# A change to a kernel

A Trainium2 kernel in Tile for eight cores. Each change is traced through the code before it is run; then its result is given, and at the end why.

## The inputs

From the reference program:

~~~python
kernel_name = 'mk_seq_postln_d1_jaxref_r4_8566f2'
~~~

The reference program's inputs, by name, type and shape, before any split over the cores:

~~~text
L0_attn_q: bfloat16 [4, 2048, 256]
L0_attn_in_proj_weight: bfloat16 [768, 256]
L0_attn_in_proj_bias: bfloat16 [768]
L0_attn_out_w: bfloat16 [256, 256]
L0_attn_out_b: bfloat16 [256]
L0_attn_rel_pe: bfloat16 [129, 16]
L0_ffn_Wr: bfloat16 [8, 256]
L0_ffn_Wqkv: bfloat16 [8, 256, 384]
L0_ffn_Wo: bfloat16 [8, 128, 256]
~~~

## The kernel

This version passes the check below. Parts that the changes do not touch are left out, as marked.

~~~python
import numpy as np
import ml_dtypes
import concourse.bass as bass
import concourse.tile as tile
from concourse import mybir
from concourse.kernels.custom_comms.mesh import (
    tile_mesh_allgather_device,
    tile_mesh_alltoall_device,
)
F32 = mybir.dt.float32
F16 = mybir.dt.float16
BF = mybir.dt.bfloat16
ACTF = mybir.ActivationFunctionType
OP = mybir.AluOpType
AX = mybir.AxisListType
GROUPS = [list(range(8))]
NB = 4
L = 2048
E = 256
PITCH = 384
# ... lines 21 to 26 left out
def _host_constants():
    bf = ml_dtypes.bfloat16
    c = {}
    c["identb"] = np.eye(128, dtype=np.float32).astype(bf)
    c["nidentb"] = (-np.eye(128, dtype=np.float32)).astype(bf)
    c["identf"] = np.eye(128, dtype=np.float32)
    c["ident64"] = np.concatenate([np.eye(64)] * 2, 0).astype(np.float16)
    c["trib"] = np.triu(np.ones((128, 128), np.float32), 1).astype(bf)
    place = np.zeros((32, 2, 128), np.float32)
    psel = np.zeros((128, 64), np.float16)
    dmask = np.zeros((32, 2), np.float32)
    col = np.zeros((128, 2), np.float32)
    for r in range(32):
        for t in range(2):
            place[r, 0, 64 * t + r] = 1.0
            place[r, 1, 64 * t + 32 + r] = 0.25
            psel[64 * t + r, 32 * t + r] = 1.0
        dmask[r, r // 16] = 0.25
    for h in range(2):
        col[64 * h + 16 : 64 * h + 32, 0] = 1.0
    col[:, 1] = np.arange(128)
    c["place"] = place
    c["psel"] = psel
    c["dmask"] = dmask
    c["cols"] = col
    c["iota256"] = np.tile(np.arange(256, dtype=np.float32), (128, 1)).astype(bf)
    inv = 1.0 / 10000.0 ** (np.arange(32, dtype=np.float64) * 2.0 / 64)
    pos = np.arange(L).reshape(16, 128).T
    ang = (pos[..., None].astype(np.float32) * inv.astype(np.float32)).astype(np.float64)
    c["rope"] = np.concatenate([np.cos(ang), np.sin(ang)], -1).astype(np.float32).astype(bf)
    i = np.arange(128)
    c["causal"] = np.where(i[:, None] >= i[None], 0.0, -1e30).astype(np.float32)
# ... lines 59 to 64 stand in the diff
    def setup(self):
        tc, nc, ins = self.tc, self.nc, self.ins
        cp = self.cp
# ... lines 68 to 87 stand in the diff
            nc.sync.dma_start(out=brow[:], in_=ib[bass.ds(pid * 32, 32), :])
# ... lines 89 to 101 stand in the diff
        self.W = cp.tile([128, 2, 96], BF, name="W")
        pv = self.psm("pv", BF)
        for j in range(2):
            for i, sec in enumerate((1, 0, 2)):
                nc.tensor.transpose(pv[:, 96 * j + 32 * i : 96 * j + 32 * i + 32], wrow[:, sec, 128 * j : 128 * j + 128], self.identb[0:32, 0:32])
        pv3 = pv[:, 0:192].rearrange("p (j c) -> p j c", j=2)
        nc.vector.tensor_copy(out=self.W[:], in_=pv3)
        nc.vector.tensor_scalar(out=self.W[:, :, 32:64], in0=pv3[:, :, 32:64], scalar1=0.25, scalar2=None, op0=OP.mult)
        drep = self.sp.tile([128, 2, 64], F32, name="drep")
        nc.vector.memset(drep[:], 0.0)
        nc.vector.tensor_tensor(
            out=drep[:, :, 0:48].rearrange("p h (b d) -> p h b d", b=3),
            in0=rel[:].unsqueeze(1).unsqueeze(1).broadcast_to([128, 2, 3, 16]),
            in1=r0b[:].unsqueeze(1).unsqueeze(1).broadcast_to([128, 2, 3, 16]),
# ... lines 116 to 122 stand in the diff
        nc.vector.tensor_tensor(out=self.T[:], in0=pt[:, 0:128], in1=th[:], op=OP.subtract)
        delta = self.sp.tile([32, 1], F32, name="delta")
# ... lines 125 to 131 stand in the diff
        nc.vector.tensor_copy(out=bfl[:], in_=brow[:])
        pw = self.psm("pw")
        for j in range(2):
            nc.tensor.matmul(pw[:, 2 * j : 2 * j + 2], wf[:, 128 * j : 128 * j + 128], dm[:, 0, 0:2], start=(j == 0), stop=True, skip_group_check=True)
        self.WC = cp.tile([128, 2, 2, 32], BF, name="WC")
        nc.vector.memset(self.WC[:], 0.0)
        pw3 = pw[:, 0:4].rearrange("p (j c) -> p j c", j=2)
        nc.vector.tensor_copy(out=self.WC[:, 0, :, 0:2], in_=pw3)
        nc.vector.tensor_tensor(out=self.WC[:, 1, :, 0:2], in0=pw3, in1=self.WC[:, 0, :, 0:2], op=OP.subtract)
        r0rep = self.sp.tile([1, 2, 64], F32, name="r0rep")
        nc.vector.memset(r0rep[:], 0.0)
        nc.vector.tensor_copy(
            out=r0rep[:, :, 0:32].rearrange("p t (h d) -> p t h d", h=2),
            in_=r0b[0:1, :].unsqueeze(1).unsqueeze(1).broadcast_to([1, 2, 2, 16]))
        r0f = r0rep[:].rearrange("p h d -> p (h d)")
        pb = self.psm("pb")
        nc.tensor.matmul(pb[:, 0:1], place[:, 0, :], bfl[:, 1:2], start=True, stop=False, skip_group_check=True)
        nc.tensor.matmul(pb[:, 0:1], place[:, 1, :], bfl[:, 0:1], start=False, stop=False, skip_group_check=True)
        nc.tensor.matmul(pb[:, 0:1], r0f, ones1[:, 0:1], start=False, stop=True, skip_group_check=True)
        nc.tensor.matmul(pb[:, 1:2], r0f, ones1[:, 0:1], start=False, stop=True, skip_group_check=True)
        nc.tensor.matmul(pb[:, 2:3], dm[:].rearrange("p r c -> p (r c)"), bfl[:, 0:1], start=False, stop=True, skip_group_check=True)
        bq2 = self.sp.tile([1, 2, 32], F32, name="bq2")
        nc.vector.tensor_scalar(out=bq2[:, 0, :], in0=brow2[:, 0, :], scalar1=0.25, scalar2=None, op0=OP.mult)
        nc.vector.tensor_copy(out=bq2[:, 1, :], in_=brow2[:, 2, :])
        nc.tensor.matmul(pb[:, 64:128], ones1[:], bq2[:].rearrange("p a b -> p (a b)"), start=False, stop=True, skip_group_check=True)
        self.bias = cp.tile([128, 3], F32, name="bias")
        nc.vector.tensor_copy(out=self.bias[:], in_=pb[:, 0:3])
# ... lines 159 to 168 stand in the diff
        self.KTb = [cp.tile([128, L], F16, name=f"KT{i}") for i in range(2)]
        self.QTb = [cp.tile([128, L], F16, name=f"QT{i}") for i in range(2)]
        for t in self.KTb:
            nc.gpsimd.memset(t[:], 1.0)
        for t in self.QTb:
            nc.gpsimd.memset(t[:], 0.0)
        self.VT = [cp.tile([128, 16, 2, 33], F16, name=f"VT{i}") for i in range(2)]
        for t in self.VT:
            nc.gpsimd.memset(t[:], 1.0)
        self.cc = cc
        self.load = load
# ... lines 180 to 190 stand in the diff
        self.iotap = cp.tile([128, 2], F32, name="iotap")
        nc.vector.tensor_copy(out=self.iotap[:, 0:1], in_=self.cols[:, 1:2])
        nc.vector.tensor_scalar(out=self.iotap[:, 1:2], in0=self.cols[:, 1:2], scalar1=128.0, scalar2=None, op0=OP.add)
        self.onesb = cp.tile([128, 128], BF, name="onesb")
        nc.vector.memset(self.onesb[:], 1.0)
        self.nhalf = cp.tile([128, 1], F32, name="nhalf")
        nc.vector.memset(self.nhalf[:], -0.5)
        ow = self.sp.tile([128, 2, E], BF, name="ow")
        nc.sync.dma_start(out=ow[:], in_=ins["L0_attn_out_w"].rearrange("(a p) e -> p a e", p=128))
# ... lines 200 to 206 stand in the diff
        nc.sync.dma_start(out=obr[:], in_=ins["L0_attn_out_b"][:].unsqueeze(0))
        self.obr = obr
        wr = self.sp.tile([8, E], BF, name="wr")
        nc.sync.dma_start(out=wr[:], in_=ins["L0_ffn_Wr"][:, :])
        wrf = self.sp.tile([8, E], F32, name="wrf")
        nc.vector.tensor_copy(out=wrf[:], in_=wr[:])
        pr = self.psm("pr")
        for j in range(2):
            nc.tensor.transpose(pr[:, 8 * j : 8 * j + 8], wrf[:, 128 * j : 128 * j + 128], self.identf[0:8, 0:8])
        self.WR = cp.tile([128, 2, 8], F32, name="WR")
        nc.vector.tensor_copy(out=self.WR[:], in_=pr[:, 0:16].rearrange("p (j c) -> p j c", j=2))
        sq = self.sp.tile([128, 2, 8], F32, name="sq")
        nc.vector.tensor_tensor(out=sq[:], in0=self.WR[:], in1=self.WR[:], op=OP.mult)
        onesf = self.sp.tile([128, 128], F32, name="onesf")
# ... lines 221 to 224 left out
        n8 = self.sp.tile([128, 8], F32, name="n8")
        nc.vector.tensor_tensor(out=n8[:], in0=pn[:, 0:8], in1=self.emask[:], op=OP.mult)
        n1 = self.sp.tile([128, 1], F32, name="n1")
        nc.vector.tensor_reduce(out=n1[:], in_=n8[:], op=OP.add, axis=AX.X)
        half = self.sp.tile([128, 1], F32, name="half")
        nc.vector.memset(half[:], 0.5)
        bnd = self.sp.tile([128, 1], F32, name="bnd")
        nc.gpsimd.tensor_tensor(out=bnd[:], in0=n1[:], in1=half[:], op=OP.pow)
        self.lo0 = cp.tile([128, 1], F32, name="lo0")
        nc.vector.tensor_scalar(out=self.lo0[:], in0=bnd[:], scalar1=-16.2, scalar2=-1e-6, op0=OP.mult, op1=OP.add)
        self.steps = []
        self.iw = []
        for k in range(6):
# ... lines 238 to 244 stand in the diff
        nc.vector.tensor_scalar(out=self.th0[:], in0=self.iw[0][:], scalar1=self.lo0[:], scalar2=None, op0=OP.add)
        self.wqkv = cp.tile([128, 2, 384], BF, name="wqkv")
# ... lines 247 to 269 stand in the diff
                    nc.vector.tensor_copy(out=xT[:, j, 1024 * i : 1024 * i + 1024], in_=p[:])
# ... lines 271 to 294 stand in the diff
            e1 = self.wp.tile([128, 512], F16, name="e1", tag="e1", bufs=1)
            nc.vector.tensor_tensor(out=e1[:], in0=H[:, 0:512], in1=H[:, 512:1024], op=op)
            nc.vector.tensor_tensor(out=e1[:, 0:256], in0=e1[:, 0:256], in1=e1[:, 256:512], op=op)
            nc.vector.tensor_tensor(out=e1[:, 0:128], in0=e1[:, 0:128], in1=e1[:, 128:256], op=op)
            e2 = self.wp.tile([128, 1], F32, name="e2", tag="e2")
            nc.vector.tensor_reduce(out=e2[:], in_=e1[:, 0:128], op=op, axis=AX.X)
            nc.vector.tensor_tensor(out=ext[:, i : i + 1], in0=e2[:], in1=self.bias[:, 1:2], op=OP.subtract)
# ... lines 302 to 308 stand in the diff
        for i, op in enumerate((OP.max, OP.min)):
            nc.vector.tensor_tensor(out=exb[:, i, :], in0=pe[:, 64 * i : 64 * i + 32], in1=ex2[:, i, :], op=op)
        yield
        VT = self.VT[b % 2]
        mexp = self.mexp[b % 2]
        for i in range(2):
            p = self.psm("pqv")
            for t in range(8):
                for j in range(2):
                    nc.tensor.matmul(p[:, 64 * t : 64 * t + 64], xT[:, j, 1024 * i + 128 * t : 1024 * i + 128 * t + 128], self.W[:, j, 32:96],
                                     start=(t == 0 and j == 0), stop=(j == 1), skip_group_check=True)
            qv = self.wp.tile([128, 8, 64], F32, name="qv", tag="qv", bufs=1)
            nc.vector.tensor_tensor(out=qv[:], in0=p[:].rearrange("p (t c) -> p t c", t=8), in1=self.bqv[:].unsqueeze(1).broadcast_to([128, 8, 64]), op=OP.add)
            yield
# ... lines 323 to 325 left out
            nc.vector.tensor_tensor(out=vs[:, :, :, 16:32], in0=vv, in1=vs[:, :, :, 0:16], op=OP.subtract)
            g1 = self.wp.tile([128, 8, 32], F32, name="g1", tag="g1", bufs=1)
            g2 = self.wp.tile([128, 8, 32], F32, name="g2", tag="g2", bufs=1)
            nc.vector.tensor_tensor(out=g1[:], in0=qv[:, :, 0:32], in1=exb[:, 0:1, :].broadcast_to([128, 8, 32]), op=OP.mult)
            nc.vector.tensor_tensor(out=g2[:], in0=qv[:, :, 0:32], in1=exb[:, 1:2, :].broadcast_to([128, 8, 32]), op=OP.mult)
# ... lines 331 to 333 left out
            nc.vector.tensor_scalar(out=mexp[:, 8 * i : 8 * i + 8, 2:4], in0=gm[:], scalar1=1.0, scalar2=4.5, op0=OP.add, op1=OP.max)
            yield
        p = self.psm("pq")
        for j in range(2):
            for i in range(2):
                for r in range(4):
                    nc.tensor.matmul(p[32 * r : 32 * r + 32, :], self.WC[:, i, j, :], xT[:, j, 512 * r : 512 * r + 512],
# ... lines 341 to 370 stand in the diff
                else:
                    r32 = self.wp.tile([128, 4, 128], F32, name="r32", tag="r32")
# ... lines 373 to 387 stand in the diff
        KT, QT, C = self.KT[b], self.QT[b], self.C[b]
        S = self.pst.tile([128, 2, 512], F32, name="S", tag="S")
        bound = min(max(128 * k - 64 - 512 * m, 0), 512)
        ks = slice(128 * k, 128 * k + 128)
        mms = []
        if bound > 0:
            mms.append((slice(0, bound), 64))
        if bound < 512:
            mms.append((slice(bound, 512), 62))
        for x, (sl, rows) in enumerate(mms):
            for h in range(2):
                nc.tensor.matmul(S[:, h, sl], KT[64 * h : 64 * h + rows, ks], QT[64 * h : 64 * h + rows, 512 * m + sl.start : 512 * m + sl.stop],
                                 start=(x == 0), stop=True, skip_group_check=True)
# ... lines 401 to 410 stand in the diff
        return P
    def values(self, b, m, k, P, first, last):
        nc = self.nc
        VT = self.VT[b % 2]
        if first:
            self.acc = [self.pa.tile([128, 512], F32, name=f"acc{r}", tag=f"acc{r}") for r in range(2)]
        for h in range(2):
            for qb in range(4):
                for r in range(2):
                    c0 = (qb * 2 + h) * 33
                    nc.tensor.matmul(self.acc[r][:, c0 : c0 + 33], P[64 * r : 64 * r + 64, 512 * h + 128 * qb : 512 * h + 128 * qb + 128],
                                     VT[64 * r : 64 * r + 64, k, h, :], start=(first and h == 0 and qb == 0), stop=True, skip_group_check=True)
        if not last:
# ... lines 424 to 430 left out
        nc.vector.tensor_tensor(out=t1[:].rearrange("p a b c -> p (a b c)"), in0=self.acc[1][:, 0:264], in1=t0[:], op=OP.add)
        rl = self.wp.tile([128, 4, 2, 1], F32, name="rl", tag="rl")
        nc.vector.reciprocal(out=rl[:], in_=t1[:, :, :, 32:33])
        nc.vector.tensor_tensor(out=t1[:, :, :, 0:16], in0=t1[:, :, :, 0:16], in1=t1[:, :, :, 16:32], op=OP.add)
        so = 4 * (m % 2)
        nc.vector.tensor_tensor(out=osend[:, so : so + 4, :].rearrange("p a (h d) -> p a h d", h=2), in0=t1[:, :, :, 0:16],
                                in1=rl[:].broadcast_to([128, 4, 2, 16]), op=OP.mult)
    def main(self):
        pend = []
        for b in range(NB):
            n = 0
            for m in range(4):
                bandk = [k for k in range(16) if 4 * m - 1 <= k <= 4 * m + 4]
                order = [k for k in range(16) if k not in bandk] + bandk
                for i, k in enumerate(order):
# ... lines 446 to 452 left out
                    pend.append((b, m, k, P, i == 0, i == 15))
                    yield b, n, done
# ... lines 455 to 457 left out
    def layernorm(self, y, out):
# ... lines 459 to 464 left out
        nc.vector.tensor_scalar(out=ve[:], in0=mv[:, 1:2], scalar1=1e-5, scalar2=None, op0=OP.add)
        rs = wp.tile([128, 1], F32, name="bnrs", tag="bnrs")
        nc.gpsimd.tensor_tensor(out=rs[:], in0=ve[:], in1=self.nhalf[:], op=OP.pow)
        nc.vector.tensor_scalar(out=out, in0=y, scalar1=mv[:, 0:1], scalar2=rs[:], op0=OP.subtract, op1=OP.mult)
    def post_x(self, b, a):
        nc, tc, fp, wp = self.nc, self.tc, self.fp, self.wp
        orecv = fp.tile([128, 8, 32], F32, name="orecv", tag="orecv")
        tile_mesh_alltoall_device(tc, orecv[:], self.osend[b, a][:], replica_groups=GROUPS)
        x0 = fp.tile([128, E], BF, name="x0", tag="x0")
        src = self.ins["L0_attn_q"][b].rearrange("(r p) e -> r p e", p=128)
        nc.sync.dma_start(out=x0[:], in_=src[bass.ds(self.pid + 8 * a, 1)].rearrange("o p e -> (o p) e"))
        for _ in range(DELAY):
# ... lines 477 to 483 stand in the diff
        nc.vector.tensor_tensor(out=ol[:], in0=p[:, 0:256], in1=oh[:], op=OP.subtract)
        yield
        p = self.psm("pj")
        for i, o in enumerate((oh, ol)):
            for j in range(2):
                nc.tensor.matmul(p[:, 0:256], o[:, 128 * j : 128 * j + 128], self.OW[:, j, :], start=(i == 0 and j == 0), stop=False)
        nc.tensor.matmul(p[:, 0:256], self.onesb[0:1, :], self.obr[:], start=False, stop=True)
        y = wp.tile([128, E], F32, name="y", tag="y")
        nc.vector.tensor_tensor(out=y[:], in0=p[:, 0:256], in1=x0[:], op=OP.add)
        x = fp.tile([128, E], F32, name="xown", tag="xown", bufs=4)
        self.layernorm(y[:], x[:])
        self.xown[b, a] = x
# ... lines 496 to 502 stand in the diff
        nc.vector.tensor_copy(out=snd[:, 0:128].bitcast(BF), in_=x[:])
        yield
        p = self.psm("plg")
        for j in range(2):
            nc.tensor.matmul(p[:, 0:8], xf[:, 128 * j : 128 * j + 128], self.WR[:, j, :], start=(j == 0), stop=(j == 1))
        nc.vector.tensor_copy(out=snd[:, 128:136], in_=p[:, 0:8])
        xall = fp.tile([128, 8, 136], F32, name="xall", tag="xall")
        tile_mesh_allgather_device(tc, xall[:], snd[:], "R p f -> S p R f", replica_groups=GROUPS)
        self.xall[b, a] = xall
        for _ in range(DELAY if a else 1):
            yield
    def post_f(self, b):
        nc, tc, fp, wp = self.nc, self.tc, self.fp, self.wp
        xall = [self.xall[b, a] for a in range(2)]
        last = b == NB - 1
        lg = wp.tile([128, 16, 8], F32, name="lg", tag="lg")
        for a in range(2):
            nc.vector.tensor_tensor(out=lg[:, 8 * a : 8 * a + 8, :], in0=xall[a][:, :, 128:136],
                                    in1=self.emask[:].unsqueeze(1).broadcast_to([128, 8, 8]), op=OP.mult)
        v = wp.tile([128, 16], F32, name="v", tag="v")
        nc.vector.tensor_reduce(out=v[:], in_=lg[:], op=OP.add, axis=AX.X)
        lo, th = self.lo0, self.th0
        for k in range(6):
            ge = wp.tile([128, 15, 16], F32, name="ge", tag="ge")
            nc.vector.tensor_tensor(out=ge[:], in0=v[:].unsqueeze(1).broadcast_to([128, 15, 16]), in1=th[:].unsqueeze(2).broadcast_to([128, 15, 16]), op=OP.is_ge)
            ct = wp.tile([128, 15], BF, name="ct", tag="ct")
            with nc.allow_low_precision(reason="counts up to 16 are exact"):
                nc.vector.tensor_reduce(out=ct[:], in_=ge[:], op=OP.add, axis=AX.X)
            yield
            yield
            p = self.psm("pct")
            nc.tensor.matmul(p[:, 0:15], self.onesb[:], ct[:], start=True, stop=True)
            if k < 5:
                nxt = wp.tile([128, 15], F32, name="nxt", tag="nxt")
                nc.vector.tensor_scalar(out=nxt[:], in0=self.iw[k + 1][:], scalar1=lo[:], scalar2=None, op0=OP.add)
            ok = wp.tile([128, 15], F32, name="ok", tag="ok")
            n = wp.tile([128, 1], F32, name="nok", tag="nok")
            nc.vector.tensor_scalar(out=ok[:], in0=p[:, 0:15], scalar1=256.0, scalar2=0.0, op0=OP.is_ge, op1=OP.add, accum_out=n[:])
            if k < 5:
                th = wp.tile([128, 15], F32, name="thr", tag="thr")
                nc.vector.scalar_tensor_tensor(out=th[:], in0=n[:].broadcast_to([128, 15]), scalar=self.steps[k][:], in1=nxt[:], op0=OP.mult, op1=OP.add)
            lo2 = wp.tile([128, 1], F32, name="lo", tag="lo")
            nc.vector.scalar_tensor_tensor(out=lo2[:], in0=n[:], scalar=self.steps[k][:], in1=lo[:], op0=OP.mult, op1=OP.add)
            lo = lo2
        sel = wp.tile([128, 16], BF, name="sel", tag="sel")
        nc.vector.tensor_scalar(out=sel[:], in0=v[:], scalar1=lo[:], scalar2=None, op0=OP.is_ge)
        inc = wp.tile([128, 16], F32, name="inc", tag="inc")
        nc.vector.tensor_tensor_scan(out=inc[:], data0=self.onesf16[:], data1=sel[:], initial=0.0, op0=OP.mult, op1=OP.add)
        exc = wp.tile([128, 16], BF, name="exc", tag="exc")
# ... lines 552 to 558 stand in the diff
        nc.vector.tensor_scalar(out=sl[:], in0=sl[:], scalar1=-1.0, scalar2=None, op0=OP.add)
        slb = fp.tile([128, 8, 2], BF, name="slb", tag="slb")
        nc.vector.tensor_copy(out=slb[:], in_=sl[:].rearrange("p (a r) -> p r a", a=2))
        slr = fp.tile([128, 8, 2], BF, name="slr", tag="slr")
        tile_mesh_alltoall_device(tc, slr[:], slb[:], replica_groups=GROUPS)
        yield
        rg = wp.tile([128, 16, 2], BF, name="rg", tag="rg")
        nc.vector.tensor_copy(out=rg[:, :, 0], in_=v[:])
# ... lines 567 to 573 stand in the diff
            for _ in range(4):
                yield
        p = self.psm("pxg")
        for q in range(16):
            for j in range(2):
                nc.tensor.matmul(p[:, 256 * j : 256 * j + 256], xall[q // 8][:, q % 8, 64 * j : 64 * j + 64].bitcast(BF), Sel[:, q, :],
                                 start=(q == 0 and j == 0), stop=(q == 15), skip_group_check=True)
            if q % 4 == 3 and q < 15 and not last:
                yield
        XgT = fp.tile([128, 2, 256], BF, name="XgT", tag="XgT")
        nc.vector.tensor_copy(out=XgT[:], in_=p[:].rearrange("p (j c) -> p j c", j=2))
        yield
        p = self.psm("prg")
        first = True
        for s in range(2):
            for q in range(16):
                nc.tensor.matmul(p[:, 128 * s : 128 * s + 64], Sel[:, q, 128 * s : 128 * s + 128], self.rope[:, q, :], start=first, stop=True, skip_group_check=True)
                first = False
                nc.tensor.matmul(p[:, 128 * s + 64 : 128 * s + 66], Sel[:, q, 128 * s : 128 * s + 128], rg[:, q, :], start=False, stop=True, skip_group_check=True)
        cs = wp.tile([128, 2, 66], F32, name="cs", tag="cs")
        nc.vector.tensor_copy(out=cs[:], in_=p[:, 0:256].rearrange("p (s c) -> p s c", s=2)[:, :, 0:66])
        yield
        ga = wp.tile([128, 2], F32, name="ga", tag="ga")
        nc.vector.tensor_tensor(out=ga[:], in0=cs[:, :, 64], in1=cs[:, :, 65], op=OP.add)
        nc.vector.tensor_scalar(out=ga[:], in0=ga[:], scalar1=-1.0, scalar2=80.0, op0=OP.mult, op1=OP.min)
        ge2 = wp.tile([128, 2], F32, name="ge2", tag="ge2")
        nc.scalar.activation(out=ge2[:], in_=ga[:], func=ACTF.Exp)
        nc.vector.tensor_scalar(out=ge2[:], in0=ge2[:], scalar1=1.0, scalar2=None, op0=OP.add)
        QK = fp.tile([128, 2, 2, 128], BF, name="QK", tag="QK")
        V = fp.tile([128, 2, 128], BF, name="V", tag="V")
        for s in range(2):
# ... lines 605 to 607 left out
            qk = p[:, 0:256].rearrange("p (x d) -> p x d", x=2)
            tc1 = wp.tile([128, 2, 2, 32], F32, name="tc1", tag="tc1")
            ts1 = wp.tile([128, 2, 2, 32], F32, name="ts1", tag="ts1")
            rot = qk[:, :, 0:64].rearrange("p x (g d) -> p x g d", g=2)
            cosb = cs[:, s, 0:32].unsqueeze(1).unsqueeze(1).broadcast_to([128, 2, 2, 32])
            sinb = cs[:, s, 32:64].unsqueeze(1).unsqueeze(1).broadcast_to([128, 2, 2, 32])
            nc.vector.tensor_tensor(out=tc1[:], in0=rot, in1=cosb, op=OP.mult)
            nc.vector.tensor_tensor(out=ts1[:], in0=rot, in1=sinb, op=OP.mult)
            nc.vector.tensor_tensor(out=QK[:, s, :, 0:32], in0=tc1[:, :, 0, :], in1=ts1[:, :, 1, :], op=OP.subtract)
            nc.vector.tensor_tensor(out=QK[:, s, :, 32:64], in0=tc1[:, :, 1, :], in1=ts1[:, :, 0, :], op=OP.add)
            nc.vector.tensor_copy(out=QK[:, s, :, 64:128], in_=qk[:, :, 64:128])
            nc.vector.tensor_copy(out=V[:, s, :], in_=p[:, 256:384])
            yield
        selT = fp.tile([128, 2, 2, 8, 128], BF, name="selT", tag="big")
# ... lines 622 to 628 stand in the diff
            yield
# ... lines 630 to 636 stand in the diff
        p = self.psm("psc")
# ... lines 638 to 646 stand in the diff
        sc = 1.0 / float(np.sqrt(128.0))
        nc.vector.tensor_scalar(out=mx[:], in0=mx[:], scalar1=-sc, scalar2=None, op0=OP.mult)
        yield
        pr = wp.tile([128, 384], F32, name="pr", tag="pr", bufs=1)
        rsum = wp.tile([128, 2], F32, name="rsum", tag="rsum")
        nc.scalar.activation(out=pr[:, 0:128], in_=sm[:, 0:128], func=ACTF.Exp, bias=mx[:, 0:1], scale=sc, accum_out=rsum[:, 0:1])
        nc.scalar.activation(out=pr[:, 128:384], in_=sm[:, 128:384], func=ACTF.Exp, bias=mx[:, 1:2], scale=sc, accum_out=rsum[:, 1:2])
        nc.vector.tensor_tensor(out=rsum[:], in0=rsum[:], in1=ge2[:], op=OP.mult)
        nc.vector.reciprocal(out=rsum[:], in_=rsum[:])
        pb = wp.tile([128, 384], BF, name="pb", tag="pb")
        nc.vector.tensor_scalar(out=pb[:, 0:128], in0=pr[:, 0:128], scalar1=rsum[:, 0:1], scalar2=None, op0=OP.mult)
        nc.vector.tensor_scalar(out=pb[:, 128:384], in0=pr[:, 128:384], scalar1=rsum[:, 1:2], scalar2=None, op0=OP.mult)
# ... lines 659 to 665 stand in the diff
        p = self.psm("pav")
        nc.tensor.matmul(p[:, 0:256], V[:, 0, :], pT[:, 0:256], start=True, stop=False, skip_group_check=True)
        nc.tensor.matmul(p[:, 128:256], V[:, 1, :], pT[:, 256:384], start=False, stop=True, skip_group_check=True)
        avT = wp.tile([128, 256], BF, name="avT", tag="avT")
        nc.vector.tensor_copy(out=avT[:], in_=p[:, 0:256])
        yield
        p = self.psm("pxp")
        for s in range(2):
            nc.tensor.matmul(p[:, 256 * s : 256 * s + 256], avT[:, 128 * s : 128 * s + 128], self.wo[:], start=(s == 0), stop=True, skip_group_check=True)
# ... lines 675 to 677 left out
        tile_mesh_allgather_device(tc, xpa[:], xp[:], "R p f -> S p R f", replica_groups=GROUPS)
        yield
        for _ in range(DELAY):
            yield
        for a in range(2):
            p = self.psm("pfin")
            for e in range(8):
                for s in range(2):
                    if e == 4 and s == 0 and not last:
                        yield
                    nc.tensor.matmul(p[:, 0:256], selT[:, s, a, e, :], xpa[:, e, 256 * s : 256 * s + 256], start=(e == 0 and s == 0), stop=(e == 7 and s == 1))
            y = wp.tile([128, E], F32, name="y", tag="y")
            nc.vector.tensor_tensor(out=y[:], in0=p[:, 0:256], in1=self.xown[b, a][:], op=OP.add)
            fin = fp.tile([128, E], BF, name="fin", tag="fin")
            self.layernorm(y[:], fin[:])
            fall = fp.tile([128, 8, E], BF, name="fall", tag="fall", bufs=1)
            tile_mesh_allgather_device(tc, fall[:], fin[:], "R p f -> S p R f", replica_groups=GROUPS)
            nc.sync.dma_start(out=self.out[b, 1024 * a : 1024 * a + 1024].rearrange("(r p) e -> p r e", p=128), in_=fall[:])
            yield
def _drain(*gens):
    for g in gens:
        for _ in g:
            pass
def kernel(tc, ins, outs):
    nc = tc.nc
    k = K(tc, ins, outs[0])
    PS = bass.MemoryType.PSUM
    with tc.tile_pool(name="cp", bufs=1) as k.cp, tc.tile_pool(name="ap", bufs=2) as k.ap, tc.tile_pool(
        name="wp", bufs=2
    ) as k.wp, tc.tile_pool(name="fp", bufs=2) as k.fp, tc.tile_pool(
        name="pst", bufs=2, space=PS
    ) as k.pst, tc.tile_pool(name="pa", bufs=1, space=PS) as k.pa, tc.tile_pool(name="pm", bufs=2, space=PS) as k.pm:
        k.KT, k.QT, k.C, k.osend, k.xown, k.xall = {}, {}, {}, {}, {}, {}
        with tc.tile_pool(name="sp", bufs=1) as k.sp:
# ... lines 712 to 714 left out
            k.onesf16 = k.cp.tile([128, 16], F32, name="onesf16")
            nc.vector.memset(k.onesf16[:], 1.0)
        with tc.tile_pool(name="pp", bufs=5, reuse_waits="tile") as k.pp:
# ... lines 718 to 720 left out
            with tc.manual_schedule(engines=engines):
                for b, n, done in k.main():
# ... lines 723 to 725 left out
                    if done is not None and done[1] % 2 == 1:
                        posts.append(k.post_x(done[0], done[1] // 2))
                        if done[1] == 3:
                            posts.append(k.post_f(done[0]))
                    while posts and next(posts[0], posts) is posts:
# ... lines 731 to 735 left out
~~~

## The check

Each version is built for the chip and then run in the instruction-level simulator with its race detector on. The run must end, and the outputs must be finite and agree with the reference within bounds. A version can fail by a data race, a semaphore race, a deadlock, NaN or inf, wrong values, a read of memory that it has not written, or a refusal by the build. The simulator fills memory that was never written with NaN and refuses most reads of bytes that still belong to an earlier tile. Tile gives a tile its slot at its first write; tiles of one tag take their slots in the order in which the code first writes them, while other ready work may be reordered; a deadlock over slots is found when the kernel is built.

## Change 1, to the kernel above

~~~diff
--- before.py
+++ after.py
@@ -59,6 +59,12 @@
     c["eye8"] = np.eye(8, dtype=np.float32)
     c["iota15"] = np.tile(np.arange(1, 16, dtype=np.float32), (128, 1))
     return c
+PACKS = {
+    "a32": (F32, ("identf", "cols", "place", "dmask")),
+    "a16": (BF, ("identb", "nidentb", "psel", "ident64")),
+    "b32": (F32, ("causal", "iota15")),
+    "b16": (BF, ("trib", "iota256", "rope")),
+}
 class K:
     def __init__(self, tc, ins, out):
         self.tc, self.nc, self.ins, self.out = tc, tc.nc, ins, out
@@ -68,20 +74,40 @@
         cc = _host_constants()
         self.pid = nc.sync.partition_id()
         pid = self.pid
-        def load(name, dt, pool=cp):
-            a = cc[name]
-            t = pool.tile(list(a.shape), dt, name="c_" + name)
-            d = nc.inline_tensor(a, name="cst_" + name)
-            nc.sync.dma_start(out=t[:], in_=d[tuple(slice(None) for _ in a.shape)])
-            return t
+        self.const = {}
+        def load(pack, eng):
+            dt, names = PACKS[pack]
+            cols = []
+            for name in names:
+                a = cc[name]
+                a = a.reshape(a.shape[0], -1)
+                a = a if dt is F32 else a.view(ml_dtypes.bfloat16)
+                full = np.zeros((128, a.shape[1]), a.dtype)
+                full[: a.shape[0]] = a
+                cols.append(full)
+            whole = np.ascontiguousarray(np.concatenate(cols, 1))
+            t = cp.tile(list(whole.shape), dt, name="c_" + pack)
+            eng.dma_start(out=t[:], in_=nc.inline_tensor(whole, name="cst_" + pack)[:, :])
+            o = 0
+            for name, a in zip(names, cols):
+                self.const[name] = t[:, o : o + a.shape[1]]
+                o += a.shape[1]
+        self.xt0 = self.load_x(0)
+        load("a16", nc.scalar)
+        load("a32", nc.scalar)
+        con = self.const
+        self.identb, self.nidentb = con["identb"], con["nidentb"]
+        self.psel, self.ident64 = con["psel"].bitcast(F16), con["ident64"].bitcast(F16)
+        self.identf, self.cols = con["identf"], con["cols"]
+        place = con["place"][0:32, :].rearrange("p (a c) -> p a c", a=2)
+        dmask = con["dmask"][0:32, :]
         wrow = self.sp.tile([32, 3, E], BF, name="wrow")
         ip = ins["L0_attn_in_proj_weight"].rearrange("(s r) e -> r s e", s=3)
         nc.sync.dma_start(out=wrow[:], in_=ip[bass.ds(pid * 32, 32), :, :])
-        self.identb = load("identb", BF)
         rel = self.sp.tile([128, 16], BF, name="rel")
-        nc.sync.dma_start(out=rel[:], in_=ins["L0_attn_rel_pe"][1:129, :])
+        nc.scalar.dma_start(out=rel[:], in_=ins["L0_attn_rel_pe"][1:129, :])
         r0b = self.sp.tile([128, 16], BF, name="r0b")
-        nc.sync.dma_start(out=r0b[:], in_=ins["L0_attn_rel_pe"][0:1, :].broadcast_to([128, 16]))
+        nc.scalar.dma_start(out=r0b[:], in_=ins["L0_attn_rel_pe"][0:1, :].broadcast_to([128, 16]))
         brow = self.sp.tile([32, 3], BF, name="brow")
         ib = ins["L0_attn_in_proj_bias"].rearrange("(s r) -> r s", s=3)
         with nc.allow_non_contiguous_dma(reason="small"):
@@ -89,13 +115,6 @@
         brow2 = self.sp.tile([1, 3, 32], BF, name="brow2")
         ib2 = ins["L0_attn_in_proj_bias"].rearrange("(s r) -> s r", s=3)
         nc.sync.dma_start(out=brow2[:], in_=ib2[:, bass.ds(pid * 32, 32)].unsqueeze(0))
-        self.identf = load("identf", F32)
-        self.cols = load("cols", F32)
-        place = load("place", F32, self.sp)
-        dmask = load("dmask", F32, self.sp)
-        self.psel = load("psel", F16)
-        self.nidentb = load("nidentb", BF)
-        self.ident64 = load("ident64", F16)
         maskk = self.cols[:, 0:1]
         ones1 = self.sp.tile([1, 128], F32, name="ones1")
         nc.vector.memset(ones1[:], 1.0)
@@ -116,7 +135,7 @@
             op=OP.subtract,
         )
         pt = self.psm("tab")
-        nc.tensor.transpose(pt[:, 0:128], drep[:].rearrange("p h d -> p (h d)"), self.identf[:])
+        nc.tensor.transpose(pt[:, 0:128], drep[:].rearrange("p h d -> p (h d)"), self.identf)
         th = self.sp.tile([128, 128], F16, name="th")
         self.T = cp.tile([128, 128], F16, name="T")
         nc.vector.tensor_scalar(out=th[:], in0=pt[:, 0:128], scalar1=maskk, scalar2=None, op0=OP.mult)
@@ -125,7 +144,7 @@
         nc.vector.tensor_copy(out=delta[:], in_=pt[0:32, 127:128])
         dm = self.sp.tile([32, 4, 32], F32, name="dm")
         nc.vector.memset(dm[:], 0.0)
-        nc.vector.tensor_scalar(out=dm[:, :, 0:2], in0=dmask[:].unsqueeze(1).broadcast_to([32, 4, 2]), scalar1=delta[:], scalar2=None, op0=OP.mult)
+        nc.vector.tensor_scalar(out=dm[:, :, 0:2], in0=dmask.unsqueeze(1).broadcast_to([32, 4, 2]), scalar1=delta[:], scalar2=None, op0=OP.mult)
         wf = self.sp.tile([32, E], F32, name="wf")
         nc.vector.tensor_copy(out=wf[:], in_=wrow[:, 0, :])
         bfl = self.sp.tile([32, 3], F32, name="bfl")
@@ -159,10 +178,11 @@
         self.bqv = cp.tile([128, 64], F32, name="bqv")
         nc.vector.tensor_copy(out=self.bqv[:], in_=pb[:, 64:128])
         self.band = nc.dram_tensor("band", [4 * L * PITCH], F16)
-        self.rr = [[cp.tile([128, 4, 384], F16, name=f"rr{s}{h}") for h in range(2)] for s in range(2)]
-        for t in self.rr[0] + self.rr[1]:
-            nc.gpsimd.memset(t[:, :, 0:128], 0.0)
-        self.dq = 0
+        self.qk = nc.dram_tensor("qk", [2 * 64 * L], F16)
+        self.aux = nc.dram_tensor("aux", [128 * 1024], F16)
+        self.rr = [cp.tile([128, 2, 4, 384], F16, name=f"rr{h}") for h in range(2)]
+        for t in self.rr:
+            nc.gpsimd.memset(t[:, :, :, 0:128], 0.0)
         self.mexp = [cp.tile([128, 16, 32], BF, name=f"mexp{i}") for i in range(2)]
         for t in self.mexp:
             nc.gpsimd.memset(t[:], 0.0)
@@ -180,11 +200,11 @@
     def setup2(self):
         nc, ins, cp, load = self.nc, self.ins, self.cp, self.load
         pid = self.pid
-        self.trib = load("trib", BF)
-        self.iota = load("iota256", BF)
-        self.rope = load("rope", BF)
-        self.causal = load("causal", F32)
-        self.iota15 = load("iota15", F32)
+        load("b32", nc.sync)
+        load("b16", nc.sync)
+        con = self.const
+        self.trib, self.iota, self.causal, self.iota15 = con["trib"], con["iota256"], con["causal"], con["iota15"]
+        self.rope = con["rope"].rearrange("p (t c) -> p t c", t=16)
         e8 = nc.inline_tensor(self.cc["eye8"], name="cst_eye8")
         self.emask = cp.tile([128, 8], F32, name="emask")
         nc.sync.dma_start(out=self.emask[:], in_=e8[bass.ds(pid, 1), :].broadcast_to([128, 8]))
@@ -200,7 +220,7 @@
         pt = self.psm("pow", BF)
         for a in range(2):
             for j in range(2):
-                nc.tensor.transpose(pt[:, 256 * j + 128 * a : 256 * j + 128 * a + 128], ow[:, a, 128 * j : 128 * j + 128], self.identb[:])
+                nc.tensor.transpose(pt[:, 256 * j + 128 * a : 256 * j + 128 * a + 128], ow[:, a, 128 * j : 128 * j + 128], self.identb)
         self.OW = cp.tile([128, 2, E], F16, name="OW")
         nc.vector.tensor_copy(out=self.OW[:], in_=pt[:, 0:512].rearrange("p (j c) -> p j c", j=2))
         obr = cp.tile([1, E], BF, name="obr")
@@ -238,7 +258,7 @@
             s = cp.tile([128, 1], F32, name=f"step{k}")
             nc.vector.tensor_scalar(out=s[:], in0=self.lo0[:], scalar1=-2.0 / 16 ** (k + 1), scalar2=None, op0=OP.mult)
             iw = cp.tile([128, 15], F32, name=f"iw{k}")
-            nc.vector.tensor_scalar(out=iw[:], in0=self.iota15[:], scalar1=s[:], scalar2=None, op0=OP.mult)
+            nc.vector.tensor_scalar(out=iw[:], in0=self.iota15, scalar1=s[:], scalar2=None, op0=OP.mult)
             self.steps.append(s)
             self.iw.append(iw)
         self.th0 = cp.tile([128, 15], F32, name="th0")
@@ -247,23 +267,24 @@
         nc.sync.dma_start(out=self.wqkv[:], in_=ins["L0_ffn_Wqkv"][0].rearrange("(j p) c -> p j c", p=128))
         self.wo = cp.tile([128, E], BF, name="wo")
         nc.sync.dma_start(out=self.wo[:], in_=ins["L0_ffn_Wo"][0])
-    def deng(self):
-        return self.nc.sync
     def psm(self, name, dt=F32):
         return self.pm.tile([128, 512 if dt is F32 else 1024], dt, name=name, tag="misc")
+    def load_x(self, b):
+        xt = self.ap.tile([128, 16, E], BF, name="xtok", tag="xtok", bufs=1)
+        for i in range(2):
+            self.nc.sync.dma_start(out=xt[:, 8 * i : 8 * i + 8, :],
+                                   in_=self.ins["L0_attn_q"][b, 1024 * i : 1024 * i + 1024].rearrange("(t p) e -> p t e", p=128))
+        return xt
     def prep(self, b):
         nc, tc, ap = self.nc, self.tc, self.ap
-        xt = ap.tile([128, 16, E], BF, name="xtok", tag="xtok", bufs=1)
-        for i in range(2):
-            nc.sync.dma_start(out=xt[:, 8 * i : 8 * i + 8, :],
-                              in_=self.ins["L0_attn_q"][b, 1024 * i : 1024 * i + 1024].rearrange("(t p) e -> p t e", p=128))
+        xt = self.load_x(b) if b else self.xt0
         yield
         xT = ap.tile([128, 2, L], BF, name="xT", tag="xT", bufs=1)
         for i in range(2):
             for j in range(2):
                 p = self.psm("ptr", BF)
                 for t in range(8):
-                    nc.tensor.transpose(p[:, 128 * t : 128 * t + 128], xt[:, 8 * i + t, 128 * j : 128 * j + 128], self.identb[:])
+                    nc.tensor.transpose(p[:, 128 * t : 128 * t + 128], xt[:, 8 * i + t, 128 * j : 128 * j + 128], self.identb)
                 if b and j:
                     nc.scalar.copy(out=xT[:, j, 1024 * i : 1024 * i + 1024], in_=p[:])
                 else:
@@ -271,24 +292,25 @@
                 yield
         KT, QT = self.KTb[b % 2], self.QTb[b % 2]
         self.KT[b], self.QT[b] = KT, QT
-        H = ap.tile([128, 1024], F16, name="H", tag="H", bufs=1)
-        Lo = ap.tile([128, 1024], F16, name="Lo", tag="Lo", bufs=1)
+        HL = ap.tile([128, 2, 1024], F16, name="HL", tag="HL", bufs=1)
+        H = HL[:, 0, :]
         for g in range(2):
             p = self.psm("pk")
             for j in range(2):
                 for t in range(2):
-                    nc.tensor.matmul(p[64 * t : 64 * t + 64, :], self.W[:, j, 0:64], xT[:, j, 1024 * t + 512 * g : 1024 * t + 512 * g + 512],
+                    nc.tensor.matmul(p[64 * t : 64 * t + 64, :], self.W[:, j, 0:64], xT[:, j, 1024 * g + 512 * t : 1024 * g + 512 * t + 512],
                                      start=(j == 0), stop=(j == 1), skip_group_check=True)
             sl = slice(512 * g, 512 * g + 512)
-            nc.vector.tensor_scalar(out=H[:, sl], in0=p[:], scalar1=self.bias[:, 0:1], scalar2=None, op0=OP.add)
-            nc.vector.scalar_tensor_tensor(out=Lo[:, sl], in0=p[:], scalar=self.bias[:, 0:1], in1=H[:, sl], op0=OP.add, op1=OP.subtract)
-            yield
-        for dst, r0, parts in ((KT, 0, (H, Lo, H)), (QT, 32, (H, H, Lo))):
+            nc.vector.tensor_scalar(out=HL[:, 0, sl], in0=p[:], scalar1=self.bias[:, 0:1], scalar2=None, op0=OP.add)
+            nc.vector.scalar_tensor_tensor(out=HL[:, 1, sl], in0=p[:], scalar=self.bias[:, 0:1], in1=HL[:, 0, sl], op0=OP.add, op1=OP.subtract)
             for t in range(2):
+                nc.sync.dma_start(out=bass.AP(self.qk, 1024 * g + 512 * t, [[L, 64], [64 * L, 2], [1, 512]]), in_=HL[64 * t : 64 * t + 64, :, sl])
+            yield
+        for dst, r0, parts in ((KT, 0, (0, 1, 0)), (QT, 32, (0, 0, 1))):
+            for blk in range(3):
                 for h in range(2):
-                    for blk in range(3):
-                        self.deng().dma_start(out=dst[64 * h + 16 * blk : 64 * h + 16 * blk + 16, 1024 * t : 1024 * t + 1024],
-                                          in_=parts[blk][64 * t + r0 + 16 * h : 64 * t + r0 + 16 * h + 16, :])
+                    nc.sync.dma_start(out=dst[64 * h + 16 * blk : 64 * h + 16 * blk + 16, :],
+                                      in_=bass.AP(self.qk, (64 * parts[blk] + r0 + 16 * h) * L, [[L, 16], [1, L]]))
         yield
         ext = self.wp.tile([128, 2], F16, name="ext", tag="ext")
         for i, op in enumerate((OP.max, OP.min)):
@@ -302,7 +324,7 @@
             yield
         pe = self.psm("pe")
         for i in range(2):
-            nc.tensor.matmul(pe[:, 64 * i : 64 * i + 64], ext[:, i : i + 1].broadcast_to([128, 128]), self.psel[:], start=(i == 0), stop=True, skip_group_check=True)
+            nc.tensor.matmul(pe[:, 64 * i : 64 * i + 64], ext[:, i : i + 1].broadcast_to([128, 128]), self.psel, start=(i == 0), stop=True, skip_group_check=True)
         ex2 = self.wp.tile([128, 2, 32], F32, name="ex2", tag="ex2")
         nc.vector.tensor_copy(out=ex2[:], in_=pe[:, 0:128].rearrange("p (a t c) -> p a t c", a=2, t=2)[:, :, 1, :])
         exb = self.wp.tile([128, 2, 32], F32, name="exb", tag="exb")
@@ -341,30 +363,29 @@
                                      start=(i == 0 and j == 0), stop=False, skip_group_check=True)
         for t in range(4):
             for r in range(4):
-                nc.tensor.matmul(p[32 * r : 32 * r + 32, 128 * t : 128 * t + 128], mexp[:, 4 * r + t, :], self.nidentb[:], start=False, stop=True, skip_group_check=True)
-        AH = ap.tile([128, 512], F16, name="AH", tag="AH", bufs=1)
-        AL = ap.tile([128, 512], F16, name="AL", tag="AL", bufs=1)
-        nc.vector.tensor_scalar(out=AH[:], in0=p[:], scalar1=self.bias[:, 2:3], scalar2=None, op0=OP.add)
-        nc.vector.scalar_tensor_tensor(out=AL[:], in0=p[:], scalar=self.bias[:, 2:3], in1=AH[:], op0=OP.add, op1=OP.subtract)
-        for h in range(2):
-            for row, src, o in ((48, AH, 2), (62, AH, 0), (63, AL, 0)):
-                for r in range(4):
-                    self.deng().dma_start(out=QT[64 * h + row : 64 * h + row + 1, 512 * r : 512 * r + 512], in_=src[32 * r + o + h : 32 * r + o + h + 1, :])
+                nc.tensor.matmul(p[32 * r : 32 * r + 32, 128 * t : 128 * t + 128], mexp[:, 4 * r + t, :], self.nidentb, start=False, stop=True, skip_group_check=True)
+        A = ap.tile([128, 2, 512], F16, name="A", tag="A", bufs=1)
+        nc.vector.tensor_scalar(out=A[:, 0, :], in0=p[:], scalar1=self.bias[:, 2:3], scalar2=None, op0=OP.add)
+        nc.vector.scalar_tensor_tensor(out=A[:, 1, :], in0=p[:], scalar=self.bias[:, 2:3], in1=A[:, 0, :], op0=OP.add, op1=OP.subtract)
+        nc.sync.dma_start(out=bass.AP(self.aux, 0, [[1024, 128], [512, 2], [1, 512]]), in_=A[:])
+        for row, x, hl in ((48, 2, 0), (62, 0, 0), (63, 0, 1)):
+            nc.sync.dma_start(out=QT[:].rearrange("(h r) (g c) -> h r g c", h=2, g=4)[:, row],
+                              in_=bass.AP(self.aux, x * 1024 + hl * 512, [[1024, 2], [32 * 1024, 4], [1, 512]]))
         yield
         band = self.band
-        self.C[b] = [[ap.tile([128, 8, 256], F16, name=f"C{s}", tag=f"C{s}", bufs=5) for s in range(2)] for m in range(4)]
+        self.C[b] = [ap.tile([128, 2, 8, 320], F16, name="C", tag="C", bufs=4) for m in range(4)]
         w0 = 0 if b == 0 else 128
         for m in range(4):
             C = self.C[b][m]
             for h in range(2):
-                rr = [self.rr[s][h] for s in range(2)]
+                rr = self.rr[h]
                 p = self.psm("prr")
                 for t in range(4):
                     tt = 4 * m + t
                     nc.tensor.matmul(p[:, 128 * t : 128 * t + 128], QT[64 * h : 64 * h + 48, 128 * tt : 128 * tt + 128], self.T[64 * h : 64 * h + 48, :],
                                      start=(t == 0), stop=True, skip_group_check=True)
                 pv = p[:].rearrange("p (t c) -> p t c", t=4)
-                hi, lo = (rr[s][:, :, 128:256] for s in range(2))
+                hi, lo = (rr[:, s, :, 128:256] for s in range(2))
                 if b == 0:
                     nc.vector.tensor_copy(out=hi, in_=pv)
                     nc.vector.tensor_tensor(out=lo, in0=pv, in1=hi, op=OP.subtract)
@@ -373,15 +394,15 @@
                     nc.scalar.copy(out=r32[:], in_=pv)
                     nc.gpsimd.tensor_copy(out=hi, in_=r32[:])
                     nc.gpsimd.tensor_tensor(out=lo, in0=r32[:], in1=hi, op=OP.subtract)
+                    yield
                 yield
                 for s in range(2):
-                    nc.vector.tensor_copy(out=rr[s][:, :, 256:384], in_=rr[s][:, :, 255:256].broadcast_to([128, 4, 128]))
-                    base = (2 * h + s) * L * PITCH + 4 * m * 128 * PITCH
-                    nc.sync.dma_start(out=bass.AP(band, base + w0, [[PITCH, 128], [128 * PITCH, 4], [1, 384 - w0]]), in_=rr[s][:, :, w0:384])
-                    for par, off in ((0, 63), (1, 127)):
-                        nc.sync.dma_start(
-                            out=C[s][64 * h : 64 * h + 64, par:8:2, :],
-                            in_=bass.AP(band, base + 64 * PITCH * par + off, [[PITCH - 1, 64], [128 * PITCH, 4], [1, 256]]))
+                    nc.vector.tensor_copy(out=rr[:, s, :, 256:384], in_=rr[:, s, :, 255:256].broadcast_to([128, 4, 128]))
+                base = (4 * h + m) * 1024 * PITCH
+                nc.sync.dma_start(out=bass.AP(band, base + w0, [[PITCH, 128], [128 * PITCH, 8], [1, 384 - w0]]),
+                                  in_=rr[:, :, :, w0:384].rearrange("p s t c -> p (s t) c"))
+                nc.sync.dma_start(out=C[64 * h : 64 * h + 64].rearrange("p s t c -> p (s t) c"),
+                                  in_=bass.AP(band, base + 63, [[PITCH - 1, 64], [64 * PITCH, 16], [1, 320]]))
                 yield
     def scores(self, b, m, k):
         nc = self.nc
@@ -401,10 +422,10 @@
         for t in range(2 * k - 1, 2 * k + 3):
             if not (8 * m <= t < 8 * m + 8):
                 continue
-            w0 = 128 * (k - (t // 2 - 1 if t % 2 == 0 else (t - 1) // 2))
+            w0 = 128 * k - 64 * t + 128
             for s in range(2):
                 for h in range(2):
-                    nc.tensor.matmul(S[:, h, 64 * (t - 8 * m) : 64 * (t - 8 * m) + 64], C[m][s][64 * h : 64 * h + 64, t - 8 * m, w0 : w0 + 128],
+                    nc.tensor.matmul(S[:, h, 64 * (t - 8 * m) : 64 * (t - 8 * m) + 64], C[m][64 * h : 64 * h + 64, s, t - 8 * m, w0 : w0 + 128],
                                      self.ident64[64 * h : 64 * h + 64, :], start=False, stop=True, skip_group_check=True)
         P = self.pp.tile([128, 1024], F16, name="P", tag="P")
         nc.scalar.activation(out=P[:], in_=S[:].rearrange("p h q -> p (h q)"), func=ACTF.Exp)
@@ -477,7 +498,7 @@
             yield
         p = self.psm("po")
         for j in range(2):
-            nc.tensor.transpose(p[:, 128 * j : 128 * j + 128], orecv[:, 4 * j : 4 * j + 4, :].rearrange("p r c -> p (r c)"), self.identf[:])
+            nc.tensor.transpose(p[:, 128 * j : 128 * j + 128], orecv[:, 4 * j : 4 * j + 4, :].rearrange("p r c -> p (r c)"), self.identf)
         oh = wp.tile([128, 256], F16, name="oh", tag="oh")
         ol = wp.tile([128, 256], F16, name="ol", tag="ol")
         nc.vector.tensor_copy(out=oh[:], in_=p[:, 0:256])
@@ -496,7 +517,7 @@
         yield
         p = self.psm("pxt")
         for j in range(2):
-            nc.tensor.transpose(p[:, 128 * j : 128 * j + 128], x[:, 128 * j : 128 * j + 128], self.identf[:])
+            nc.tensor.transpose(p[:, 128 * j : 128 * j + 128], x[:, 128 * j : 128 * j + 128], self.identf)
         xf = wp.tile([128, 256], F32, name="xf", tag="xf")
         nc.vector.tensor_copy(out=xf[:], in_=p[:, 0:256])
         snd = fp.tile([128, 136], F32, name="xsend", tag="xsend")
@@ -552,7 +573,7 @@
         nc.vector.tensor_tensor(out=exc[:], in0=inc[:], in1=sel[:], op=OP.subtract)
         yield
         p = self.psm("psl")
-        nc.tensor.matmul(p[:, 0:16], self.trib[:], sel[:], start=True, stop=False)
+        nc.tensor.matmul(p[:, 0:16], self.trib, sel[:], start=True, stop=False)
         nc.tensor.matmul(p[:, 0:16], self.onesb[:], exc[:], start=False, stop=True)
         sl = wp.tile([128, 16], F32, name="sl", tag="sl")
         nc.vector.scalar_tensor_tensor(out=sl[:], in0=p[:, 0:16], scalar=1.0, in1=sel[:], op0=OP.add, op1=OP.mult)
@@ -567,7 +588,7 @@
         nc.vector.tensor_tensor(out=rg[:, :, 1], in0=v[:], in1=rg[:, :, 0], op=OP.subtract)
         Sel = fp.tile([128, 16, 256], BF, name="Sel", tag="big")
         for q in range(16):
-            (nc.vector if last or q % 2 else nc.gpsimd).tensor_scalar(out=Sel[:, q, :], in0=self.iota[:], scalar1=sl[:, q : q + 1], scalar2=None, op0=OP.is_equal)
+            (nc.vector if last or q % 2 else nc.gpsimd).tensor_scalar(out=Sel[:, q, :], in0=self.iota, scalar1=sl[:, q : q + 1], scalar2=None, op0=OP.is_equal)
             if q % 4 == 3 and not last:
                 yield
         if not last:
@@ -622,7 +643,7 @@
         for a in range(2):
             p = self.psm("psr", BF)
             for e in range(8):
-                nc.tensor.transpose(p[:, 128 * e : 128 * e + 128], slr[:, e, a : a + 1].broadcast_to([128, 128]), self.identb[:])
+                nc.tensor.transpose(p[:, 128 * e : 128 * e + 128], slr[:, e, a : a + 1].broadcast_to([128, 128]), self.identb)
             for s in range(2):
                 nc.vector.tensor_scalar(out=selT[:, s, a, :, :], in0=p[:].rearrange("p (e t) -> p e t", e=8),
                                         scalar1=self.iotap[:, s : s + 1], scalar2=None, op0=OP.is_equal)
@@ -630,7 +651,7 @@
         p = self.psm("pqt", BF)
         for x in range(2):
             for s in range(2):
-                nc.tensor.transpose(p[:, 256 * x + 128 * s : 256 * x + 128 * s + 128], QK[:, s, x, :], self.identb[:])
+                nc.tensor.transpose(p[:, 256 * x + 128 * s : 256 * x + 128 * s + 128], QK[:, s, x, :], self.identb)
         QKT = fp.tile([128, 2, 256], BF, name="QKT", tag="QKT")
         nc.vector.tensor_copy(out=QKT[:], in_=p[:, 0:512].rearrange("p (x c) -> p x c", x=2))
         yield
@@ -638,9 +659,9 @@
         nc.tensor.matmul(p[:, 0:128], QKT[:, 0, 0:128], QKT[:, 1, 0:128], start=True, stop=True, skip_group_check=True)
         nc.tensor.matmul(p[:, 128:384], QKT[:, 0, 128:256], QKT[:, 1, :], start=False, stop=True, skip_group_check=True)
         sm = wp.tile([128, 384], F32, name="sm", tag="sm", bufs=1)
-        nc.vector.tensor_tensor(out=sm[:, 0:128], in0=p[:, 0:128], in1=self.causal[:], op=OP.add)
+        nc.vector.tensor_tensor(out=sm[:, 0:128], in0=p[:, 0:128], in1=self.causal, op=OP.add)
         nc.vector.tensor_copy(out=sm[:, 128:256], in_=p[:, 128:256])
-        nc.vector.tensor_tensor(out=sm[:, 256:384], in0=p[:, 256:384], in1=self.causal[:], op=OP.add)
+        nc.vector.tensor_tensor(out=sm[:, 256:384], in0=p[:, 256:384], in1=self.causal, op=OP.add)
         mx = wp.tile([128, 2], F32, name="mx", tag="mx")
         nc.vector.tensor_reduce(out=mx[:, 0:1], in_=sm[:, 0:128], op=OP.max, axis=AX.X)
         nc.vector.tensor_reduce(out=mx[:, 1:2], in_=sm[:, 128:384], op=OP.max, axis=AX.X)
@@ -659,7 +680,7 @@
         yield
         p = self.psm("ppt", BF)
         for i in range(3):
-            nc.tensor.transpose(p[:, 128 * i : 128 * i + 128], pb[:, 128 * i : 128 * i + 128], self.identb[:])
+            nc.tensor.transpose(p[:, 128 * i : 128 * i + 128], pb[:, 128 * i : 128 * i + 128], self.identb)
         pT = wp.tile([128, 384], BF, name="pT", tag="pT")
         nc.vector.tensor_copy(out=pT[:], in_=p[:, 0:384])
         yield
~~~

### Trace

1. The hunks in order.
 - Four packed constant tiles replace ten small ones. `place` and `dmask` move from `sp` to `cp`.
 - `xt0` is loaded in `setup`, and some small loads go to the scalar queue.
 - `rr` becomes `[128, 2, 4, 384]` ×2. DRAM scratch `qk` and `aux` are new, and `deng` is gone.
 - `H` and `Lo` merge into `HL` with a new token order. KT/QT are filled through `qk`.
 - `AH` and `AL` merge into `A`, with rows 48, 62 and 63 filled through `aux`.
 - Tag `C` has `[128, 2, 8, 320]` with `bufs=4`, where C0/C1 had 5 each. The `band` layout changes and one `yield` is added for b > 0.
 - `scores` has a new `w0`. The rest drops `[:]` from constants.

2. Do the packs keep their bits? `a.view(ml_dtypes.bfloat16)` reinterprets fp16 `psel` and `ident64`, both 2 bytes per element. The tile is BF on both sides, so nothing is cast. `.bitcast(F16)` restores the type. 1.0 in fp16 is 0x3C00, finite as bf16. Offsets in `a16` are 0, 128, 256 and 320, total 384. In `a32` they are 0, 128, 130 and 386, total 388. `place` is 32×256, padded to 128 rows, then cut by `[0:32, :]` and split as a=2. Rope is 16·64 = 1024 columns, split as t=16. Every name is in `const` before its first printed read: `a16`/`a32` at the head of `setup`, `b32`/`b16` at the head of `setup2`. Names and bits agree.

3. Is `load_x` usable in `setup`? `ap` is opened before `sp`. The tile has tag `xtok`, one buffer, first written for b = 0. `prep(0)` takes `self.xt0`; b = 1 writes the slot next, after the b = 0 transposes. In order.

4. Key and query order. Group g, half t now computes columns `1024 * g + 512 * t`. The write goes to offset `1024 * g + 512 * t` with `[[L, 64], [64 * L, 2], [1, 512]]`; the source `HL[64t:64t+64, :, sl]` is [64, 2, 512]. For g=0, t=1 the columns are 512..1023; for g=1, t=1 they are 1536..2047. Reads start at row `64 * parts + r0 + 16 * h`. W holds sections (1, 0, 2), so K is at r0 = 0 and Q at 32. Block lists (0,1,0) and (0,0,1) match (H, Lo, H) and (H, H, Lo). The highest row is 64 + 32 + 16 + 15 = 127, inside 2·64 rows.

5. Do the extrema survive the new token order? A partition of half t now reduces over different tokens, but `psel` puts both halves side by side and `op` joins `pe[:, 64i:64i+32]` with `ex2`. The union is all 2048 tokens, so the max and min stay.

6. Row fill through `aux`. The write covers `[[1024,128],[512,2],[1,512]]`, all 131072 elements. The read for (48, 2, 0) starts at 2048, with h stepping 1024 and g stepping 32·1024: that is partition 32g + 2 + h, the old `src[32 * r + o + h]`. Row 63 reads hl = 1, the low part. The destination is [2, 4, 512]: h steps 64 partitions as the leading dimension, and g and c stay within a row. The DMA page of the Trainium skill warns about partition steps in non-leading dimensions; here only dim 0 moves partitions. The form is legal on that count.

7. Band write. Base is `(4h+m)·1024·PITCH`; for h=1, m=3 the end is 8·1024·PITCH, exactly 4·L·PITCH. The source merges s (stride 4·384) with t (stride 384) into 8 blocks of 128 rows. For b > 0 columns 0..127 are skipped; b = 0 wrote them from the zeroed `t[:, :, :, 0:128]`. Columns 256..383 are filled by the vector copy before the DMA.

8. Band read. Element (p, 8s+t, c) is row 64(8s+t)+p, column 63 − p + c. At p=0 the columns are 63..382; at p=63 they are 0..319. All lie inside 384 columns that were written. In `scores`, `w0 = 128k − 64t + 128`: t = 2k−1 gives 192, 2k gives 128, 2k+1 gives 64, 2k+2 gives 0. The largest end is 320. The old odd case was 128k − 64t + 64 on a window starting 64 columns later, which is equal. The slice is the same data.

9. Is DRAM reuse ordered? `qk` is rewritten in the next `prep`, as `band` is rewritten per batch. Each access names its tensor in a `bass.AP`, and Tile tracks RAW and WAR from the access history. The DMA page says queue order alone does not order two transfers; the completion wait Tile emits does. No second name hides these bytes.

10. Space. `C` was 2·5·4096 = 40960 bytes per partition and is 4·10240 = 40960. `HL` and `A` equal their pairs, and `rr` is 12288 both ways. `cp` grows by about 1 KiB, which `sp` loses while it is open. The full total cannot be formed, since several tiles are left out.

11. Can four `C` slots lock? C[b+1][m] now takes the slot of C[b][m], whose last reader is the last `scores(b, m, k)`, the sixteenth step of m. Before, C[b+1][m] took the slot of C[b][m−1]. For b > 0 there are about 16 yields before the band part, and then three per (m, h) instead of two. The added `yield` moves the m-th first write from about 4m to 6m resumptions into that part. The scores of m end at step 16m + 15, so the m = 3 write must follow the batch's last scores or wait for them.

12. What happens if that DMA waits? It sits on the sync queue. `scores(b, ...)` reads KT, QT and C of batch b, loaded earlier, so it does not need this DMA directly. An indirect cycle needs another transfer, such as an `x0` load or a band write, ordered behind it, with vector and tensor work stalled on that. Whether sync is among `engines`, and how `prep` is paced against n, stands in lines 718 to 720, 723 to 725 and 731 to 735, left out. The printed lines therefore show no cycle, only a tighter slot supply. Correction to step 10: equal bytes there do not mean equal slack in slots.

13. New operands. `identb`, `trib`, `iota` and `causal` are SBUF slices of the same dtype and partitions as before. `self.causal` at byte 0 and `iota15` at byte 512 are 4-byte aligned. `ident64[64*h : 64*h+64, :]` starts on the same partition as the `C` slice.

14. Weighing. Index arithmetic agrees everywhere and the written bytes precede their reads. The riskiest new access is the `C` DMA with `bufs=4`; for data it is closed by step 8, and for slots the scores' independence of it together with the added `yield` makes a cycle less likely. The remaining doubt is a deadlock from unseen pacing, then space. The forecast is a pass, with deadlock the leading alternative.

Verdict before the run: it passes the check (chance of passing: 64 in 100).

### Result

The version passed the check.

## Why change 1 passed

A near version read memory that it had not written, or went out of bounds:

~~~text
concourse.bass_interp.WorkerFailure: Worker process crashed during simulation: 1 (exit code 1), 2 (exit code 1), 3 (exit code 1), 4 (exit code 1), 5 (exit code 1), 6 (exit code 1), 7 (exit code 1), 8 (exit code 1)
Worker 1 raised ValueError: KT0_199: access pattern [[131072, 2], [1, 32768]] at element offset 0, with 2-byte elements, spans bytes [0, 65536) of each partition, counted from the tensor's first byte there, but the tensor's bytes there are [0, 4096). On trn2 a run past the end does not wrap into the next partition: it lands on whatever is allocated after the tensor in the same one. Keep the access inside the tensor, or allocate one tensor that covers the whole range
[cut]
~~~

From that version to this one:

~~~diff
--- before.py
+++ after.py
@@ -309,6 +309,7 @@
         for dst, r0, parts in ((KT, 0, (0, 1, 0)), (QT, 32, (0, 0, 1))):
             for blk in range(3):
-                nc.sync.dma_start(out=dst[:].rearrange("(h s r) c -> h s r c", h=2, s=4)[:, blk],
-                                  in_=bass.AP(self.qk, (64 * parts[blk] + r0) * L, [[16 * L, 2], [L, 16], [1, L]]))
+                for h in range(2):
+                    nc.sync.dma_start(out=dst[64 * h + 16 * blk : 64 * h + 16 * blk + 16, :],
+                                      in_=bass.AP(self.qk, (64 * parts[blk] + r0 + 16 * h) * L, [[L, 16], [1, L]]))
         yield
         ext = self.wp.tile([128, 2], F16, name="ext", tag="ext")
~~~

The place that could most easily break is the fill of KT and QT from `qk`, where 16 rows for each of two heads must land on partitions 64h + 16·blk onward. The passing lines make one DMA per head, with destination `dst[64 * h + 16 * blk : 64 * h + 16 * blk + 16, :]`: dim 0 steps one row of the tile and each run is 2048 fp16 elements, 4096 bytes.

The near version used one DMA on `"(h s r) c -> h s r c"` with `[:, blk]`. There h became dim 0 and r, which also steps whole partitions, came later. The message prints the result: `[[131072, 2], [1, 32768]]`. The step 131072 is 64 rows of 2048; the run 32768 is 16 rows of 2048 merged, 65536 bytes against the 4096 the tile has in a partition. The Trainium skill's pages on SBUF and DMA state the rule, and the message repeats it: partitions come from dim 0 alone, and a later step continues inside the same partition.

The row fill `QT[:].rearrange("(h r) (g c) -> h r g c", h=2, g=4)[:, row]` keeps a rearranged destination and is sound: only h moves partitions, and g and c cover 4·512 = 2048 elements of one row.

On a chip. No chip run of this version is shown, and a pass in the simulator leaves that open.

The trace in hindsight. The forecast was right. Step 6 decided it in part: it applied the dim-0 rule to the `aux` row fill. Step 4 checked the source offsets of the KT and QT fill but not its destination, which is where the near version broke, so the closest risk was closed for one of the two fills only.

Step 1 is false in "replace ten small ones": the packs name 4 + 4 + 2 + 3 = 13 constants.

Steps 11 and 12 left open whether four `C` slots can deadlock, since the pacing stands in left-out lines, and step 10 left the space total open. The pass settles both for this build.

To carry over. When per-block DMAs into SBUF are merged through a rearranged view, write out the destination's step and count per dimension and check that only dim 0 moves partitions and that the rest stays within the tile's row.
